# A change to a kernel

A Trainium2 kernel in raw Bass. Each change is traced through the code before it is run; then its result is given, and at the end why.

## The inputs

From the reference program:

~~~python
kernel_name = 'mk_adaln_ffn_d4_seqx_r8_4fa4eb'
~~~

The reference program's inputs, by name, type and shape:

~~~text
x: float32 [64, 32, 512]
cond_128: float32 [64, 128]
fside_S_0: float32 [32]
L0_cond_weight: float32 [32, 8, 9]
L0_cond_c_weight: float32 [32, 128]
L0_ffn_W_org: float32 [512, 512]
L0_ffn_lora_down: float32 [8, 512, 64]
L0_ffn_lora_up: float32 [8, 64, 512]
L0_ffn_lora_keys: float32 [8, 128]
L0_ffn_Wq: float32 [128, 512]
L1_cond_W0: float32 [128, 128]
L1_cond_b0: float32 [128]
L1_cond_W1: float32 [128, 128]
L1_cond_b1: float32 [128]
L1_cond_W2: float32 [128, 8]
L1_cond_b2: float32 [8]
L1_cond_weight: float32 [8, 32, 32, 1]
L1_cond_bias_k: float32 [8, 32]
L1_ffn_A_w: float32 [512, 512]
L1_ffn_B_w: float32 [512, 512]
L1_ffn_Wq_w: float32 [16, 512]
L1_ffn_keys: float32 [64, 16]
L2_cond_weight: float32 [32, 8, 9]
L2_cond_c_weight: float32 [32, 128]
L2_ffn_W: float32 [512, 512]
L2_ffn_b: float32 [512]
L2_ffn_A: float32 [512, 32]
L2_ffn_Bmat: float32 [32, 512]
L2_ffn_LiMEs: float32 [8, 32]
L3_cond_W0: float32 [128, 128]
L3_cond_b0: float32 [128]
L3_cond_W1: float32 [128, 128]
L3_cond_b1: float32 [128]
L3_cond_W2: float32 [128, 8]
L3_cond_b2: float32 [8]
L3_cond_weight: float32 [8, 32, 32, 1]
L3_cond_bias_k: float32 [8, 32]
L3_ffn_W: float32 [512, 512]
L3_ffn_bias: float32 [512]
L3_ffn_A: float32 [16, 16, 512]
L3_ffn_Bf: float32 [16, 512, 16]
L3_ffn_coeffs: float32 [16]
L3_ffn_scales: float32 [16]
~~~

## The kernel

This version passes the check below. Parts that the changes do not touch are left out, as marked.

~~~python
from contextlib import ExitStack
import concourse.bass as bass
from concourse import mybir
ALU = mybir.AluOpType
ACT = mybir.ActivationFunctionType
AX = mybir.AxisListType
F32 = mybir.dt.float32
F32R = mybir.dt.float32r
P = 128
B, S, D = 64, 32, 512
R, M = 4, 128
TB = P // S
NT = B // TB
G = 4
NG = NT // G
GB = G * TB
CG = 4
CO = S // CG
E0 = 8
K1 = 8
E1, RANK1 = 64, 8
Z2, E2 = 32, 8
ZS = 3 * Z2
# ... lines 24 to 30 stand in the diff
    for n in sizes:
        starts.append(starts[-1] + n)
    return starts
C_IDENT, C_BLK, C_FSIDE, C_MB, C_MW2, C_MB2, C_KEYS0, C_LIMES, C_SB, C_E3, C_LO, C_ALL = \
    columns(P, TB, 1, 4, 2 * K1, 2 * K1, E0, ZS, 1, 4, 2)
S_COND, S_CTX, S_MW, S_WQ0, S_SLICE, S_ALL = columns(B, 2 * P, 4 * P, D, R * SLICES)
T_A2T, T_LIMEST, T_WQ1, T_KEYS1, T_MBK, T_ALL = columns(D, E2, D, E1, 2 * S)
def build(nc, t_in, out, scratch, scratch_agg, scratch_bias):
    ctx = ExitStack()
    with ctx:
# ... lines 41 to 45 left out
        WA = [[sb(f"wa{j}_{h}", [P, 4, D], F32R) for h in ("hi", "lo")] for j in range(3)]
        WB_at = -(-nc.sbuf_base // 32) * 32
        WB = [[sb(f"wb{j}_{h}", [P, 4, D], F32R) for h in ("hi", "lo")] for j in range(2)]
        worg, lora_dn, lora_up = WA
        w2, w3 = WA[0], WA[1]
        a1, b1 = WB
        ST_at = -(-nc.sbuf_base // 32) * 32
        ST = [sb(f"st_{h}", [P, G, D], F32R) for h in ("hi", "lo")]
        def over(name, shape, at, room_at, room, dt=F32):
            size = 4
            for n in shape[1:]:
                size *= n
            assert at + size <= room
            return nc.alloc_sbuf_tensor_at(name, shape, dt, offset=room_at + at)
        def over_wb(name, shape, at):
            return over(name, shape, at, WB_at, 4 * 4 * D * 4)
        def over_st(name, shape, at):
            return over(name, shape, at, ST_at, 2 * G * D * 4)
        def over_up(name, shape, at, dt=F32):
            return over(name, shape, WA_ROOM + at, WA_at, 3 * WA_ROOM // 2, dt)
        KB = 1024
        WA_ROOM = 2 * 2 * 4 * D * 4
        raw_dn = over_wb("raw_dn", [P, 4, D], 0)
        KS = 64 + K1
        kernels = over_wb("kernels", [KS, 2, S * S], 8 * KB)
        agg_out = over_wb("agg_out", [B, 2, S * S], 16 * KB)
        raw_up = over_wb("raw_up", [P, 4, D], 24 * KB)
# ... lines 73 to 75 left out
        w3_raw = over_wb("w3_raw", [P, 4, D], 24 * KB)
        setup = over_st("setup", [P, S_ALL], 0)
        setup32 = over_st("setup32", [Z2, T_ALL], 7 * KB)
        hid = over_st("hid", [P, 2, 2, B], 14 * KB + 512)
        a3_raw = over_st("a3_raw", [P, 2, D], 0)
        b3_raw = over_st("b3_raw", [P, 2, D], 4 * KB)
        b3_scaled = over_st("b3_scaled", [P, 2, D], 8 * KB)
        bmat = over_st("bmat", [ZS + 2, D], 12 * KB)
        bmat_t = over_st("bmat_t", [ZS + 2, D], 14 * KB)
# ... lines 85 to 92 left out
        x = sb("x", [P, NT, D])
        raw_org = x[:, NT - G:NT, :]
        F = sb("F", [P, G, D])
        YB_at = [-(-nc.sbuf_base // 32) * 32]
        YB = [[sb(f"y{j}_{h}", [P, R, G * P], F32R) for h in ("hi", "lo")] for j in range(2)]
        Y = YB[0]
        y_all = sb("y_all", [P, R, G * P])
        xf_at = -(-nc.sbuf_base // 32) * 32
        xf = sb("xf", [P, G, TB, M + 2])
# ... lines 102 to 108 stand in the diff
        att = over_y1("att", [B, 2, 96], 4 * KB)
        attR = over_y1("att_r3", [KS, 2, B], 5 * KB, F32R)
        fside = sb("fside", [P, CG])
        agg = sb("agg", [P, NT, S])
        sc_p = sb("sc_p", [GB, E0, 64])
        stage = sb("stage", [P, 2, D])
# ... lines 115 to 117 left out
        ctx_b = sb("ctx_b", [P, 2, CG, B])
        bias_t = sb("bias_t", [P, 2, B])
# ... lines 120 to 122 left out
        bias3 = sb("bias3", [P, D])
        act_table = sb("act_table", [1, 1])
        att_nm = sb("att_nm", [B, 2])
        att_e = sb("att_e", [B, 2, K1])
        att_s = sb("att_s", [B, 2])
        att_r = sb("att_r", [B, 2])
        attT = sb("attT", [KS, 2, B])
# ... lines 130 to 141 left out
        amax_all = sb("amax_all", [P, 2])
        ascale = sb("ascale", [P, 2])
        arecip = sb("arecip", [P, 2])
        lgs = sb("lgs", [P, 4, NT])
        e3w = sb("e3w", [P, 2])
# ... lines 147 to 153 stand in the diff
            xf0_in y0_ps y0_f y0_turned y0_hi y0_lo y_ps y_f y_turned mix_f_act mix_f_dve mix_turned y_hi y_lo ysum_done
            sc0_ps sc0_max sc0_exp sc0_inv coef_p coef_ps coef_sb h_ps h_f h_hi h_lo ff_ps x_new
            stage_hi stage_lo
            sct_ps sct_sb sc1_ps sc1_sb top_a took_a top_b took_b top_neg gate_exp gate_sum gate_ready
            z_ps zg_f zt_ps zt_hi zt_lo
            sl_zero sl_ps sl_sb sl_low z_low z2_sb z2_copies anc_ps anc_sb sl_top sl_diag max_ps max_all anc_eps anc_inv
            lg_step lg_exp lg_sig w_ready wT_ps wT_sb pm_ps zp_ready zp_hi zp_lo ones2_set bm_hi bm_lo bm_m bm_ready delta_ps delta_new
# ... lines 161 to 166 stand in the diff
            return 16 * G * i + 16 * (G * (layer // 2 * NG + 1) - G // 2)
        def mix_bank(i):
            return (1, 0, 1, 2)[i]
        def agg_bank(j, h):
            return (2 + h, 3 * h)[j]
# ... lines 172 to 184 left out
        def _(sp):
            sp.dma_start(stage[:, 0, 0:3 * P], t_in["conv0"]).then_inc(s["conv0_in"], 16)
            xh_dram = t_in["x"].rearrange("(n b) i r m -> n (i r) b m", b=TB)
            for t in range(G):
                if t == G // 2:
                    sp.dma_start(raw_org, t_in["worg"]).then_inc(s["org_in"], 16)
                sp.dma_start(xf[:, t, :, 1:M + 1], xh_dram[t]).then_inc(s["xf_in"] if t >= G // 2 else s["xf0_in"], 16)
            sp.dma_start(setup[:, S_WQ0:S_ALL], t_in["setup"][:, S_WQ0:S_ALL]).then_inc(s["setup2_in"], 16)
            sp.dma_start(setup32[:, :], t_in["setup32"]).then_inc(s["setup2_in"], 16)
            sp.wait_ge(s["kern_zero"], 1)
            for k in range(3):
                sp.dma_start(kernels[32 * k:32 * k + K1, :, :], t_in["kernels"]).then_inc(s["kernels_in"], 16)
# ... lines 197 to 199 left out
            a1_dram = t_in["a1"].rearrange("p (c n) -> p c n", c=4)
# ... lines 201 to 206 left out
            def next_xhat(i):
                sp.wait_ge(s["y_ps"], upto(0, i, G - 1))
                for t in range(G):
                    sp.dma_start(xf[:, t, :, 1:M + 1], xh_dram[bass.ds(i * G + (G + t), 1)].rearrange("a p b m -> (a p) b m"))\
                        .then_inc(s["xf_in"], 16)
            def stage1_in(i, first=False):
                if first:
                    sp.wait_ge(s["conv_w"], 2 * CG)
# ... lines 215 to 233 left out
            with sp.Fori(0, NG - 1) as i:
                sp.wait_ge(s["stage_lo"], i + 2 * NG)
                sp.dma_start(stage[:, 0], w2_dram[:, bass.ds(i, 1), :].rearrange("p a n -> p (a n)")).then_inc(s["w2s_in"], 16)
                for t in range(G):
                    sp.wait_ge(s["x_new"], upto(1, i, t))
# ... lines 239 to 242 left out
            for t in range(G):
                sp.dma_start(xf[:, t, :, 1:M + 1], refill[t]).then_inc(s["xf_in"], 16)
            sp.wait_ge(s["y_ps"], upto(2, 0, G - 1))
            for t in range(G):
                sp.dma_start(xf[:, t, :, 1:M + 1], refill[G + t]).then_inc(s["xf_in"], 16)
            for t in range(G):
                sp.wait_ge(s["x_new"], upto(1, NG - 1, t))
# ... lines 250 to 254 left out
            sp.dma_start(bias3[:, :], t_in["bias3"].broadcast_to((P, D))).then_inc(s["b3_in"], 16)
# ... lines 256 to 258 left out
            with sp.Fori(1, NG - 1) as i:
                sp.wait_ge(s["y_ps"], upto(2, i, G - 1))
                for t in range(G):
                    sp.dma_start(xf[:, t, :, 1:M + 1], refill[bass.ds(i * G + (G + t), 1)].rearrange("a p b m -> (a p) b m"))\
                        .then_inc(s["xf_in"], 16)
            out_tok = out.rearrange("(n b) i r m -> n (b i) (r m)", b=TB)
            with sp.Fori(0, NG) as i:
                for t in range(G):
                    sp.wait_ge(s["x_new"], upto(3, i, t))
# ... lines 268 to 270 left out
        def _(act):
            copy = nc.scalar.activation
            act.dma_start(setup[:, 0:S_WQ0], t_in["setup"][:, 0:S_WQ0]).then_inc(s["setup_in"], 16)
            act.dma_start(cst[:, :], t_in["cst"]).then_inc(s["cst_in"], 16)
            act.wait_ge(s["ones_set"], 1)
            nc.scalar.activation(act_table[:, :], ones[0:1, 0:1], ACT.Gelu).then_inc(s["gelu_table"], 1)
            def conv_y_hi(layer, i, r):
                act.wait_ge(s["y_turned"], upto(layer // 2, i, CG - 1))
                y_hi = Y[0] if layer == 0 else y_of(layer, i)[0]
                copy(y_hi[:, r, :], y_all[:, r, :], ACT.Copy).then_inc(s["y_hi"], 1)
            def first_y_hi(r, half):
                part = slice(half * G * P // 2, (half + 1) * G * P // 2)
                act.wait_ge(s["y_turned"] if half else s["y0_turned"], CG)
                copy(Y[0][:, r, part], y_all[:, r, part], ACT.Copy).then_inc(s["y_hi"] if half else s["y0_hi"], 1)
            def gelu(k):
                for j in range(2):
                    act.wait_ge(s["hid_ps"], 2 * k + 2)
                    copy(hid[:, j, k, :], pb[6][:, (2 * k + j) * B:(2 * k + j + 1) * B], ACT.Gelu,
                         bias=cst[:, C_MB + 2 * j + k:C_MB + 2 * j + k + 1]).then_inc(s["hid_sb"], 1)
            def raw_hi(j, raw, c):
                copy(WA[j][0][:, c], raw[:, c, :], ACT.Copy).then_inc(s["raw_hi"], 1)
            def exp0_of(i):
                act.wait_ge(s["sc0_max"], i + 1)
                copy(sc_e[:, :], pb[0][0:GB, 0:E0], ACT.Exp, bias=sc_nm[:, 0:1], accum_out=sc_s[:, 0:1]).then_inc(s["sc0_exp"], 1)
            def coef_copy(i):
                act.wait_ge(s["coef_ps"], i + 1)
                copy(coef[:, :, :], pb[1][:, 0:4 * GB].rearrange("p (c b) -> p c b", c=4), ACT.Copy).then_inc(s["coef_sb"], 1)
            def h_hi(i):
                for c in range(4):
                    act.wait_ge(s["h_f"], 4 * i + (c + 1))
                    copy(ST[0][:, c], F[:, c], ACT.Copy).then_inc(s["h_hi"], 1)
            def stage_hi(dst, i, slot):
                copy(dst[:, bass.ds(i, 1), :].rearrange("p a n -> p (a n)"), stage[:, slot], ACT.Copy).then_inc(s["stage_hi"], 1)
            def stage1_hi(i):
# ... lines 305 to 310 stand in the diff
                raw_hi(0, raw_org, c)
            for r in range(R):
# ... lines 313 to 328 stand in the diff
            act.wait_ge(s["tables_ps"], 3)
            copy(kq0[:, :, :], pb[0][:, 0:R * E0].rearrange("p (r e) -> p r e", r=R), ACT.Copy,
                 scale=1.0 / (S * float(P) ** 0.5)).then_inc(s["kq0_sb"], 1)
            slices = setup[:, S_SLICE:S_ALL].rearrange("p (r e) -> p r e", r=R)
            copy(slices[:, :, ZS:ZS + E2], pb[0][:, R * E0:R * (E0 + E2)].rearrange("p (r e) -> p r e", r=R), ACT.Copy)\
                .then_inc(s["delta_slice_sb"], 1)
            act.wait_ge(s["kq1_zero"], 1)
            copy(KQ1[:, :, 0:E1], pb[0][:, 64:64 + R * E1].rearrange("p (r e) -> p r e", r=R), ACT.Copy).then_inc(s["kq1_hi"], 1)
            act.wait_ge(s["attT_ps"], 1)
            copy(attT[:, :, :], pb[1][0:KS, 0:2 * B].rearrange("p (j b) -> p j b", j=2), ACT.Copy).then_inc(s["attT_sb"], 1)
            copy(attR[:, :, :], pb[1][0:KS, 0:2 * B].rearrange("p (j b) -> p j b", j=2), ACT.Copy).then_inc(s["att_hi"], 1)
            def agg_copy(j, h):
                act.wait_ge(s["agg_ps"], 2 * j + h + 1)
                copy(agg_out[:, j, h * D:(h + 1) * D], pb[agg_bank(j, h)][0:B, :], ACT.Copy).then_inc(s["agg_sb"], 1)
            exp0_of(0)
            act.wait_ge(s["bias_ps"], 1)
            copy(bias_t[:, :, :], pb[1][:, 4 * B:6 * B].rearrange("p (j n) -> p j n", j=2), ACT.Copy).then_inc(s["bias_sb"], 1)
# ... lines 346 to 354 left out
            copy(SL[:, :, 0:Z2], slices[:, :, 0:Z2], ACT.Copy).then_inc(s["slice_w_hi"], 1)
            copy(SL[:, :, ZS:SLICES], slices[:, :, ZS:SLICES], ACT.Copy).then_inc(s["slice_w_hi"], 1)
            act.wait_ge(s["slice_w_lo"], 2)
            h_hi(0)
            act.wait_ge(s["dn_lo"], 4)
# ... lines 360 to 365 left out
            def slice_copy(i):
# ... lines 367 to 369 left out
                copy(sl_lo[ZS:SLICES, 0:G * P // 2], pb[0][2 * Z2:2 * Z2 + 2 * E2, 1:G * P:2], ACT.Copy).then_inc(s["sl_low"], 1)
                if i:
                    act.wait_ge(s["z2_sb"], i)
                copy(sl_lo[0:Z2, :], pb[0][Z2:2 * Z2, :], ACT.Copy).then_inc(s["z_low"], 1)
            def z2_copy(i):
                act.wait_ge(s["z2_sb"], i + 1)
                group = slice(i * (G * P), (i + 1) * (G * P))
                for k in range(1, 3):
                    copy(z2[k * Z2:(k + 1) * Z2, group], z2[0:Z2, group], ACT.Copy).then_inc(s["z2_copies"], 1)
# ... lines 379 to 384 left out
            def mix_y(layer, i):
                act.wait_ge(s["bias_sb"], 1)
                for b in range(dve_banks(layer), TB):
                    act.wait_ge(s["y_ps"], upto(layer, i, b))
                    if layer == 1 and i == 0:
                        act.wait_ge(s["h_lo"], 4 * (NG - 1) + b + 1)
                    for t in range(G):
                        batch = (i * G + t) * TB + b
                        last = copy(F[:, b, t * P:(t + 1) * P], pb[b][:, t * P:(t + 1) * P], ACT.Identity,
                                    bias=bias_t[:, layer // 2, batch:batch + 1])
                    last.then_inc(s["mix_f_act"], 1)
            def mix_y_hi(layer, i):
                act.wait_ge(s["mix_turned"], upto(layer // 2, i, TB - 1))
                for r in range(R):
                    copy(y_of(layer, i)[0][:, r, :], y_all[:, r, :], ACT.Copy).then_inc(s["y_hi"], 1)
            mix_y(1, 0)
            mix_y_hi(1, 0)
            for i in range(NG):
                act.wait_ge(s["sct_ps"], i + 1)
                for h in range(2):
                    half = slice(h * G * P // 2, (h + 1) * G * P // 2)
                    copy(scT[:, half], pb[0][:, half], ACT.Copy).then_inc(s["sct_sb"], 1)
                for t in range(G):
                    act.wait_ge(s["top_neg"], i + 1)
                    copy(ge[:, t], sc1[:, t], ACT.Exp, bias=g_nm[:, t:t + 1]).then_inc(s["gate_exp"], 1)
                act.wait_ge(s["w2s_in"], 16 * i + 16)
                stage_hi(w2[0], i, 0)
                for t in range(G):
                    act.wait_ge(s["zt_ps"], G * i + (t + 1))
                    copy(ST[0][:, t], pb[t][:, :], ACT.Copy).then_inc(s["zt_hi"], 1)
# ... lines 415 to 425 left out
            act.wait_ge(s["ff_ps"], upto(2, 1, G - 1))
# ... lines 427 to 431 left out
            copy(BM[:, :], bmat[:, :], ACT.Copy).then_inc(s["bm_hi"], 1)
            z2_copy(3)
            act.wait_ge(s["lg_step"], 4)
            copy(lg[:, 3], lg[:, 2], ACT.Exp).then_inc(s["lg_exp"], 1)
            act.wait_ge(s["lg_step"], 8)
            copy(lg[:, 6], lg[:, 5], ACT.Exp, scale=-2.0).then_inc(s["lg_sig"], 1)
            def mix_w_sb(i):
                act.wait_ge(s["wT_ps"], i + 1)
                copy(w2T[:, i], pb[mix_bank(i)][0:E2, :], ACT.Copy).then_inc(s["wT_sb"], 1)
            def zp_hi(i):
# ... lines 442 to 444 left out
                copy(ZP[0:ZS, :], zp[:, i], ACT.Copy).then_inc(s["zp_hi"], 1)
            def w3_hi(c):
                act.wait_ge(s["w3_f"], c + 1)
                copy(w3[0][:, c], w3_raw[:, c], ACT.Copy).then_inc(s["w3_hi"], 1)
# ... lines 449 to 463 left out
                    zp_hi(i + 1)
                mix_y_hi(3, i)
        @block.gpsimd
        def _(pool):
            for j in range(CG):
                per_row = t_in["cst"][j * CO:(j + 1) * CO, C_FSIDE:C_FSIDE + 1].unsqueeze(0).broadcast_to((P // CO, CO, 1))
                pool.dma_start(fside[:, j:j + 1], per_row, allow_slow_non_contiguous=True).then_inc(s["fside_in"], 16)
            nc.gpsimd.memset(SL[:, :, 2 * Z2 + 2 * E2:ZS].bitcast(F32), 0.0).then_inc(s["sl_zero"], 1)
            def lo(dst, v, hi):
                return nc.gpsimd.tensor_tensor(dst, v, hi.bitcast(F32), ALU.subtract)
            def up_lo(c):
                pool.wait_ge(s["raw_hi"], 8 + c + 1)
                lo(lora_up[1][:, c], raw_up[:, c, :], lora_up[0][:, c]).then_inc(s["up_lo"], 1)
            def h_lo(i):
                for c in range(4):
                    pool.wait_ge(s["h_hi"], 4 * i + (c + 1))
                    lo(ST[1][:, c], F[:, c], ST[0][:, c]).then_inc(s["h_lo"], 1)
            def stage_lo(w, i, slot, n):
# ... lines 482 to 488 stand in the diff
                    part = slice(h * D, (h + 1) * D)
                    lo(kern_r[64:KS, j, part], kernels[64:KS, j, part], kern_r[64:KS, j, part]).then_inc(s["kern_lo"], 1)
            pool.wait_ge(s["kern_lo"], 4)
            for c in range(4):
                up_lo(c)
            h_lo(0)
            for j, w in enumerate((a1, b1)):
                stage_lo(w, 0, j, j + 1)
            with pool.Fori(1, NG) as i:
                h_lo(i)
                for j, w in enumerate((a1, b1)):
# ... lines 500 to 508 left out
            def add_bias(i):
                pool.wait_ge(s["y_ps"], upto(3, i, G - 1))
                for t in range(G):
                    nc.gpsimd.tensor_tensor(x_tile(i, t), x_tile(i, t), bias3[:, :], ALU.add).then_inc(s["bias3_added"], 1)
# ... lines 513 to 520 left out
        def _(dve):
            tt, stt, ts = nc.vector.tensor_tensor, nc.vector.scalar_tensor_tensor, nc.vector.tensor_scalar
            nc.vector.memset(ones[:, :], 1.0).then_inc(s["ones_set"], 1)
            nc.vector.memset(KQ1[:, :, :].bitcast(F32), 0.0).then_inc(s["kq1_zero"], 1)
            def conv_w_by_group(k):
                for j in range(CG):
                    rows = slice(32 * j, 32 * j + 32)
                    nc.vector.tensor_copy(conv_w[k][rows, :, :].rearrange("p d (r o) -> p d r o", r=R),
                                          stage[rows, k, 0:3 * P].rearrange("p (d r o) -> p d r o", d=3, r=R)[:, :, :, j * CO:(j + 1) * CO])\
# ... lines 530 to 535 stand in the diff
                   ctx_b[:, layer // 2, j, bass.ds(i * GB, GB)].unsqueeze(2).broadcast_to((P, GB, S)),
                   ALU.add).then_inc(s["y_f"], 1)
            def conv_turn(layer, i, j):
                dve.wait_ge(s["y_f"], upto(layer // 2, i, j))
                nc.vector.transpose(y_all.rearrange("p r (n j o) -> p j n r o", n=GB, j=CG)[:, j], F[:, j]).then_inc(s["y_turned"], 1)
            def conv_y_lo(layer, i, r):
                dve.wait_ge(s["y_hi"], upto(layer, i, r))
                y_hi, y_lo = Y if layer == 0 else y_of(layer, i)
                tt(y_lo[:, r, :], y_all[:, r, :], y_hi[:, r, :].bitcast(F32), ALU.subtract).then_inc(s["y_lo"], 1)
            def sum_rows(r):
                nc.vector.reduce_sum(ysum[:, r, :], y_all[:, r, :].rearrange("p (n o) -> p n o", n=GB), AX.X).then_inc(s["ysum_done"], 1)
            def add_to_x(layer, i, t, scale=None):
                dve.wait_ge(s["ff_ps"], upto(layer, i, t))
# ... lines 549 to 551 left out
                if scale:
                    stt(xt, pb[4 + t][:, :], scale, xt, ALU.mult, ALU.add).then_inc(s["x_new"], 1)
                else:
                    tt(xt, pb[4 + t][:, :], xt, ALU.add).then_inc(s["x_new"], 1)
            def softmax0(i):
# ... lines 557 to 561 left out
                ts(sc_p[:, :, :], sc_e[:, :].unsqueeze(2).broadcast_to((GB, E0, 64)), sc_r[:, 0:1], None, ALU.mult).then_inc(s["coef_p"], 1)
            def experts0(i):
                dve.wait_ge(s["coef_sb"], i + 1)
                for c in range(4):
                    dve.wait_ge(s["h_ps"], 4 * i + (c + 1))
                    tt(F[:, c].rearrange("p (b o) -> p b o", b=GB), pb[(c + 2) % 4][:, :].rearrange("p (b o) -> p b o", b=GB),
                       coef[:, c, :].unsqueeze(2).broadcast_to((P, GB, S)), ALU.mult).then_inc(s["h_f"], 1)
            def conv0_y_next(i):
                for j in range(CG):
                    dve.wait_ge(s["h_lo"], 4 * i + (j + 1))
                    conv_y(0, i + 1, j)
# ... lines 573 to 585 stand in the diff
                part = slice(half * G * P // 2, (half + 1) * G * P // 2)
                dve.wait_ge(s["y_ps"] if half else s["y0_ps"], j + 1)
                tt(F[:, j, part].rearrange("p (n m) -> p n m", n=HB), pb[j][:, part].rearrange("p (n m) -> p n m", n=HB),
                   ctx_b[:, 0, j, half * HB:(half + 1) * HB].unsqueeze(2).broadcast_to((P, HB, S)),
                   ALU.add).then_inc(s["y_f"] if half else s["y0_f"], 1)
            def first_turn(j, half):
                part = slice(half * G * P // 2, (half + 1) * G * P // 2)
                dve.wait_ge(s["y_f"] if half else s["y0_f"], j + 1)
                nc.vector.transpose(y_all[:, :, part].rearrange("p r (n j o) -> p j n r o", n=HB, j=CG)[:, j], F[:, j, part])\
                    .then_inc(s["y_turned"] if half else s["y0_turned"], 1)
            def first_y_lo(r, half):
                part = slice(half * G * P // 2, (half + 1) * G * P // 2)
                dve.wait_ge(s["y_hi"] if half else s["y0_hi"], r + 1)
                tt(Y[1][:, r, part], y_all[:, r, part], Y[0][:, r, part].bitcast(F32), ALU.subtract)\
                    .then_inc(s["y_lo"] if half else s["y0_lo"], 1)
            def org_lo(c):
                dve.wait_ge(s["raw_hi"], c + 1)
                tt(worg[1][:, c], raw_org[:, c, :], worg[0][:, c].bitcast(F32), ALU.subtract).then_inc(s["org_lo"], 1)
            def dn_lo(c):
# ... lines 605 to 610 stand in the diff
                    first_turn(j, half)
                if half == 0:
                    org_lo(0)
                for r in range(R):
                    first_y_lo(r, half)
                    if half == 0 and r < R - 1:
# ... lines 617 to 619 left out
            for j in range(2):
                nc.vector.reduce_max(att_nm[:, j:j + 1], pb[6][0:B, 4 * B + j * K1:4 * B + (j + 1) * K1], AX.X, negate=True)\
                    .then_inc(s["att_max"], 1)
            for r in range(R):
                sum_rows(r)
            for j in range(2):
                dve.wait_ge(s["att_exp"], j + 1)
                nc.vector.reciprocal(att_r[:, j:j + 1], att_s[:, j:j + 1]).then_inc(s["att_inv"], 1)
            for j in range(2):
# ... lines 629 to 635 stand in the diff
               ALU.subtract).then_inc(s["kq1_lo"], 1)
# ... lines 637 to 642 stand in the diff
            slices_f = setup[:, S_SLICE:S_ALL].rearrange("p (r e) -> p r e", r=R)
            tt(SL[:, :, Z2:2 * Z2], slices_f[:, :, 0:Z2], SL[:, :, 0:Z2].bitcast(F32), ALU.subtract).then_inc(s["slice_w_lo"], 1)
            tt(SL[:, :, 2 * Z2:2 * Z2 + 2 * E2], slices_f[:, :, ZS:SLICES], SL[:, :, ZS:SLICES].bitcast(F32),
               ALU.subtract).then_inc(s["slice_w_lo"], 1)
            dve.wait_ge(s["conv2_in"], 16)
            conv_w_by_group(1)
            tt(e3w[:, :], cst[:, C_E3:C_E3 + 2], cst[:, C_E3 + 2:C_E3 + 4], ALU.mult).then_inc(s["e3_ready"], 1)
            experts0(0)
            dve.wait_ge(s["x_in"], 16 * NG)
            with dve.Fori(1, NG) as i:
                conv0_y_next(i - 1)
                for j in range(CG):
# ... lines 655 to 667 left out
            def mix_y(layer, i):
                dve.wait_ge(s["bias_sb"], 1)
                for b in range(dve_banks(layer)):
                    dve.wait_ge(s["y_ps"], upto(layer, i, b))
                    if layer == 1 and i == 0:
                        dve.wait_ge(s["h_lo"], 4 * (NG - 1) + b + 1)
                    tt(F[:, b].rearrange("p (t n) -> p t n", t=G), pb[b][:, :].rearrange("p (t n) -> p t n", t=G),
                       bias_t[:, layer // 2, i * GB:(i + 1) * GB].rearrange("p (t b) -> p t b", t=G)[:, :, b:b + 1]
                       .broadcast_to((P, G, P)), ALU.add).then_inc(s["mix_f_dve"], 1)
            def mix_turn(layer, i, banks=range(TB)):
                dve.wait_ge(s["y_hi"], upto(layer, i, 0) - 1)
# ... lines 679 to 684 left out
            def mix_y_lo(layer, i, phases=range(R)):
                y_hi, y_lo = y_of(layer, i)
                for r in phases:
                    dve.wait_ge(s["y_hi"], upto(layer, i, r))
                    tt(y_lo[:, r, :], y_all[:, r, :], y_hi[:, r, :].bitcast(F32), ALU.subtract).then_inc(s["y_lo"], 1)
# ... lines 690 to 696 left out
            def layer1(i):
                group_no = i + 1
                tile_no = [G * i + (t + 1) for t in range(G)]
                def zt_lo(t):
                    dve.wait_ge(s["zt_hi"], tile_no[t])
                    tt(ST[1][:, t], pb[t][:, :], ST[0][:, t].bitcast(F32), ALU.subtract).then_inc(s["zt_lo"], 1)
# ... lines 703 to 709 left out
                ts(g_nm[:, :].unsqueeze(2), top[:, :, 0, 0:1], -1.0, None, ALU.mult).then_inc(s["top_neg"], 1)
# ... lines 711 to 728 left out
                for t in range(G):
                    if t == G - 1:
                        zt_lo(0)
                    dve.wait_ge(s["z_ps"], tile_no[t])
# ... lines 733 to 739 left out
                if i == NG - 1:
                    for j in range(CG):
                        conv_y(2, 0, j)
                    dve.wait_ge(s["y_hi"], 2 * NT)
# ... lines 744 to 757 left out
            def spread_max():
                dve.wait_ge(s["sl_top"], NG)
                tt(sl_diag[ZS:SLICES, :].rearrange("p (i e) -> p i e", i=NG),
                   cst[ZS:SLICES, ZS:SLICES].unsqueeze(1).broadcast_to((2 * E2, NG, 2 * E2)),
                   sl_top[ZS:SLICES, :].unsqueeze(2).broadcast_to((2 * E2, NG, 2 * E2)), ALU.mult).then_inc(s["sl_diag"], 1)
# ... lines 763 to 767 left out
            def slices(i):
# ... lines 769 to 771 left out
                stt(sl_ring[ZS:SLICES, :].rearrange("p (j two) -> p j two", two=2), pairs(pb[0][ZS:SLICES, 1:G * P:2]),
                    cst[ZS:SLICES, C_SB:C_SB + 1], pairs(sl_lo[ZS:SLICES, 0:G * P // 2]), ALU.add, ALU.add).then_inc(s["sl_sb"], 1)
                dve.wait_ge(s["z_low"], i + 1)
                tt(z2[0:Z2, i * (G * P):(i + 1) * (G * P)], pb[0][0:Z2, :], sl_lo[0:Z2, :], ALU.add).then_inc(s["z2_sb"], 1)
# ... lines 776 to 786 left out
            def conv2_turn(i):
                dve.wait_ge(s["y_hi"], upto(2, i - 1, R - 1))
# ... lines 789 to 847 left out
            def w3_sum(c):
                dve.wait_ge(s["w3_ps"], c + 1)
                tt(w3_raw[:, c], pb[w3_bank(c)][:, :], w3_raw[:, c], ALU.add).then_inc(s["w3_f"], 1)
# ... lines 851 to 872 left out
            tt(lg[:, 0], lg[:, 7], per_tile(lgs[:, 3]), ALU.mult).then_inc(s["w_ready"], 1)
# ... lines 874 to 877 left out
            def zp_lo(i):
                dve.wait_ge(s["zp_hi"], i + 1)
                tt(ZP[Z2:2 * Z2, :], zp[Z2:2 * Z2, i], ZP[Z2:2 * Z2, :].bitcast(F32), ALU.subtract).then_inc(s["zp_lo"], 1)
            def add_delta(i, t):
                dve.wait_ge(s["delta_ps"], G * i + (t + 1))
                xt = x_tile(i, t)
                tt(xt, pb[t][:, :], xt, ALU.add).then_inc(s["delta_new"], 1)
# ... lines 885 to 924 left out
        def _(pe):
            mm = nc.tensor.matmul
            def mm3(out, lh, ll, rh, rl, first, last):
                mm(out, lh, rh, start=first, stop=False, skip_group_check=True)
                mm(out, lh, rl, start=False, stop=False, skip_group_check=True)
                return mm(out, ll, rh, start=False, stop=last, skip_group_check=True)
            def conv(layer, i):
                w = conv_w[layer // 2]
                for d in range(3):
                    for j in range(CG):
                        rows = slice(32 * j, 32 * j + 32)
                        for q in range(M // 32):
                            last = mm(pb[j][32 * q:32 * q + 32, :].rearrange("p (t b m) -> p t b m", t=G, b=TB), w[rows, d, :],
                                      xf[rows, :, :, d + 32 * q:d + 32 * q + 32], start=(d == 0), stop=(d == 2),
                                      tile_position=(32 * j, 32 * q), skip_group_check=True)
                        if d == 2:
                            last.then_inc(s["y_ps"], 1)
            def first_conv(half):
                w, t0 = conv_w[0], half * G // 2
                for d in range(3):
                    for j in range(CG):
                        rows = slice(32 * j, 32 * j + 32)
                        for q in range(M // 32):
                            last = mm(pb[j][32 * q:32 * q + 32, half * G * P // 2:(half + 1) * G * P // 2]
                                      .rearrange("p (t b m) -> p t b m", t=G // 2, b=TB), w[rows, d, :],
                                      xf[rows, t0:t0 + G // 2, :, d + 32 * q:d + 32 * q + 32], start=(d == 0), stop=(d == 2),
                                      tile_position=(32 * j, 32 * q), skip_group_check=True)
                        if d == 2:
                            last.then_inc(s["y_ps"] if half else s["y0_ps"], 1)
            def bank_read(layer, i, t):
                pe.wait_ge(s["x_new"], upto(layer, i, t) - G)
            def from_y(layer, i, t, w, last_group=True, phases=range(R)):
                y_hi, y_lo = Y if layer == 0 else y_of(layer, i)
                for r in phases:
                    if t == 0:
                        pe.wait_ge(s["y_hi"], upto(layer, i, r))
                        pe.wait_ge(s["y_lo"], upto(layer, i, r))
                    last = mm3(pb[4 + t][:, :], y_hi[:, r, t * P:(t + 1) * P], y_lo[:, r, t * P:(t + 1) * P],
                               w[0][:, r, :], w[1][:, r, :], r == 0, last_group and r == R - 1)
                return last
            def scores0(i):
                pe.wait_ge(s["ysum_done"], upto(0, i, G - 1))
                for r in range(R):
                    last = mm(pb[0][0:GB, 0:E0], ysum[:, r, :], kq0[:, r, :], start=(r == 0), stop=(r == R - 1), skip_group_check=True)
# ... lines 969 to 995 left out
            def up0_and_next(i):
                pe.wait_ge(s["xf_in"], xf_bytes(0, i + 1))
# ... lines 998 to 1001 left out
                up0_part_of(i, 1)
                for t in range(G):
                    up0_last(i, t)
            pe.wait_ge(s["kq1_zero"], 1)
            for _ in range(WARM_UP):
# ... lines 1007 to 1020 stand in the diff
                    mm(pb[6][:, (2 * k + j) * B:(2 * k + j + 1) * B], setup[:, w:w + P], condT if k == 0 else hid[:, j, 0, :],
                       start=(j == 0), stop=True, skip_group_check=True).then_inc(s["hid_ps"], 1)
            def tables(part):
                for r in range(R):
                    if part == 0:
                        last = mm(pb[0][:, r * E0:(r + 1) * E0], setup[:, S_WQ0 + r * M:S_WQ0 + (r + 1) * M], cst[:, C_KEYS0:C_KEYS0 + E0],
                                  start=(r == 0), stop=True, skip_group_check=True)
                    elif part == 1:
                        last = mm(pb[0][:, 32 + r * E2:32 + (r + 1) * E2], setup32[:, T_A2T + r * M:T_A2T + (r + 1) * M],
                                  setup32[:, T_LIMEST:T_LIMEST + E2], start=False, stop=True, skip_group_check=True)
                    else:
                        last = mm(pb[0][:, 64 + r * E1:64 + (r + 1) * E1], setup32[0:16, T_WQ1 + r * M:T_WQ1 + (r + 1) * M],
                                  setup32[0:16, T_KEYS1:T_KEYS1 + E1], start=False, stop=True, skip_group_check=True)
                last.then_inc(s["tables_ps"], 1)
            pe.wait_ge(s["conv_w"], CG)
            pe.wait_ge(s["border_set"], 1)
# ... lines 1037 to 1042 stand in the diff
            pe.wait_ge(s["y0_f"], CG)
            first_conv(1)
            def first_from_y(t, r):
                pe.wait_ge(s["y_hi"] if t >= G // 2 else s["y0_hi"], r + 1)
                pe.wait_ge(s["y_lo"] if t >= G // 2 else s["y0_lo"], r + 1)
# ... lines 1048 to 1059 left out
            pe.wait_ge(s["ones_set"], 1)
            for j in range(2):
                att_ps = pb[6][0:B, 4 * B + j * K1:4 * B + (j + 1) * K1]
                mm(att_ps, hid[:, j, 1, :], cst[:, C_MW2 + j * K1:C_MW2 + (j + 1) * K1], start=(j == 0), stop=False, skip_group_check=True)
                last = mm(att_ps, ones[0:1, 0:B], cst[0:1, C_MB2 + j * K1:C_MB2 + (j + 1) * K1], start=False, stop=True, skip_group_check=True)
            last.then_inc(s["att_ps"], 1)
            pe.wait_ge(s["setup2_in"], 32)
# ... lines 1067 to 1073 stand in the diff
                    tables(2)
            pe.wait_ge(s["att_max"], 2)
            pe.wait_ge(s["att_exp"], 2)
            first_from_y(2, 0)
            pe.wait_ge(s["att_ready"], 2)
            for j in range(2):
                last = nc.tensor.transpose(pb[1][0:KS, j * B:(j + 1) * B], att[:, j, 0:KS], ident[0:B, 0:B])
# ... lines 1081 to 1089 left out
            for j in range(2):
                for q in range(M // 32):
                    last = mm(pb[1][32 * q:32 * q + 32, (4 + j) * B:(5 + j) * B], setup32[0:K1, T_MBK + j * S:T_MBK + (j + 1) * S],
                              attT[0:K1, j, :], start=(j == 0), stop=True, tile_position=(0, 32 * q), skip_group_check=True)
            last.then_inc(s["bias_ps"], 1)
            def mix_kernels(j):
                for h in range(2):
                    mm(pb[agg_bank(j, h)][0:B, :], attR[:, j, :], kern_r[:, j, h * D:(h + 1) * D], start=True, stop=True)\
                        .then_inc(s["agg_ps"], 1)
            pe.wait_ge(s["y_f"], CG)
# ... lines 1100 to 1104 left out
            pe.wait_ge(s["dn_lo"], 4)
# ... lines 1106 to 1118 left out
            def layer0(i):
                for t in range(G - 1):
                    bank_read(0, i, t)
                    from_y(0, i, t, worg, last_group=False)
                scores0(i)
                bank_read(0, i, G - 1)
                from_y(0, i, 3, worg, last_group=False, phases=range(R - 1))
                pe.wait_ge(s["coef_p"], i + 1)
                from_y(0, i, 3, worg, last_group=False, phases=range(R - 1, R))
# ... lines 1128 to 1133 left out
            def mix(layer, i):
                for t in range(G):
                    for b in range(TB):
                        rows = slice(S * b, S * b + S)
                        for q in range(M // 32):
                            last = mm(pb[b][32 * q:32 * q + 32, t * P:(t + 1) * P].rearrange("p (r m) -> p r m", r=R),
                                      agg[rows, i * G + t, :],
                                      x[rows, i * G + t, :].rearrange("p (r q m) -> p q r m", r=R, q=M // 32)[:, q],
                                      start=True, stop=True, tile_position=(S * b, 32 * q), skip_group_check=True)
# ... lines 1143 to 1151 left out
                up0_last(NG - 1, t)
            def turn_z(i, t):
                pe.wait_ge(s["zg_f"], G * i + (t + 1))
                for c in range(4):
                    last = nc.tensor.transpose(pb[t][:, c * P:(c + 1) * P], F[:, t, c * P:(c + 1) * P], ident)
# ... lines 1157 to 1183 stand in the diff
                        turn_z(i, 3)
                    if t == 2:
                        pe.wait_ge(s["zt_lo"], G * (i + 1))
                        if i < NG - 1:
                            pe.wait_ge(s["x_new"], upto(0, i + 1, G - 1))
                            mix(1, i + 1)
                        else:
                            pe.wait_ge(s["conv_w"], 2 * CG)
                            pe.wait_ge(s["xf_in"], xf_bytes(2, 0))
# ... lines 1193 to 1203 left out
            def apply_w2(i, t, phases=range(R)):
                bank_read(2, i, t)
                last = from_y(2, i, t, w2, phases=phases)
                if phases[-1] == R - 1:
                    last.then_inc(s["ff_ps"], 1)
            def slices(i):
                y_hi, y_lo = y_of(2, i)
                if i:
                    pe.wait_ge(s["z2_sb"], i)
                for r in range(R):
                    pe.wait_ge(s["y_hi"], upto(2, i, r))
                    pe.wait_ge(s["y_lo"], upto(2, i, r))
                    mm(pb[0][0:SLICES, :], SL[:, r, :], y_hi[:, r, :], start=(r == 0), stop=False, skip_group_check=True)
                    last = mm(pb[0][0:SLICES, :], SL[:, r, :], y_lo[:, r, :], start=False, stop=(r == R - 1), skip_group_check=True)
# ... lines 1218 to 1226 left out
            def conv2(i):
                pe.wait_ge(s["z2_sb"], i)
                pe.wait_ge(s["anc_sb"], i)
                pe.wait_ge(s["xf_in"], xf_bytes(2, i))
                conv(2, i)
            slices(0)
            apply_w2(0, 0, phases=range(3))
            anchors(0)
            apply_w2(0, 0, phases=range(3, 4))
# ... lines 1236 to 1239 left out
            apply_w2(1, 0, phases=range(3))
            anchors(1)
            apply_w2(1, 0, phases=range(3, 4))
# ... lines 1243 to 1245 left out
            pe.wait_ge(s["y_turned"], upto(1, 2, CG - 1))
            pe.wait_ge(s["xf_in"], xf_bytes(2, 3))
            conv(2, 3)
            apply_w2(1, 3)
            pe.wait_ge(s["y_f"], upto(1, 3, CG - 1))
            slices(2)
            apply_w2(2, 0, phases=range(3))
            anchors(2)
            apply_w2(2, 0, phases=range(3, 4))
            slices(3)
            apply_w2(2, 1, phases=range(3))
            anchors(3)
            apply_w2(2, 1, phases=range(3, 4))
            pe.wait_ge(s["sl_diag"], 1)
            mm(pb[2][:, 0:NG * 2 * E2], ones[ZS:SLICES, :], sl_diag[ZS:SLICES, :], start=True, stop=True).then_inc(s["max_ps"], 1)
# ... lines 1261 to 1276 left out
            def mix_limes(i):
                pe.wait_ge(s["wT_sb"], i + 1)
                mm(pb[limes_bank(i)][0:ZS, :], cst[0:E2, C_LIMES:C_LIMES + ZS], w2T[:, i, :], start=True, stop=True).then_inc(s["pm_ps"], 1)
            def deltas(i):
                pe.wait_ge(s["zp_hi"], i + 1)
                pe.wait_ge(s["zp_lo"], i + 1)
                for t in range(G):
                    mm(pb[t][:, :], ZP[:, t * P:(t + 1) * P], BM[:, :], start=True, stop=True).then_inc(s["delta_ps"], 1)
# ... lines 1285 to 1312 left out
            pe.wait_ge(s["mix_turned"], upto(1, 0, TB - 1))
# ... lines 1314 to 1320 left out
            for i in range(NG):
# ... lines 1322 to 1331 left out
                if i < NG - 2:
                    pe.wait_ge(s["mix_turned"], upto(1, i + 1, TB - 1))
                    deltas(i + 2)
                apply_w3(i, 3)
def kernel(**inputs):
# ... lines 1337 to 1358 left out
        for at, v in parts:
# ... lines 1360 to 1383 left out
    setup = pack(P, S_ALL,
# ... lines 1385 to 1427 left out
~~~

## The check

Each version is built for the chip and then run in the instruction-level simulator with its race detector on. The run must end, and the outputs must be finite and agree with the reference within bounds. A version can fail by a data race, a semaphore race, a deadlock, NaN or inf, wrong values, a read of memory that it has not written, or a refusal by the build. The simulator fills memory that was never written with NaN and refuses most reads of bytes that still belong to an earlier tile.

## Change 1, to the kernel above

~~~diff
--- before.py
+++ after.py
@@ -24,7 +24,7 @@
 SLICES = ZS + 2 * E2
 EPS = 1e-6
 WARM_UP = 8
-KEEP_UP = 4
+KEEP_UP = 2
 TAKEN = -3.0e38
 def columns(*sizes):
     starts = [0]
@@ -102,7 +102,7 @@
         ZP = over("zp_r", [ZS + 2, G * P], 0, xf_at, G * D * 4, F32R)
         BM = over("bmat_r", [ZS + 2, D], 2 * KB, xf_at, G * D * 4, F32R)
         conv_w = [sb(f"conv{j}", [P, 3, R * CO]) for j in range(2)]
-        ctx_w = over("ctx_w", [P, 2, CG, R * CO], 2 * 4 * G * P * R, YB_at[0], 4 * 4 * G * P * R)
+        ctx_w = over("ctx_w", [P, 2, CG, P], 2 * 4 * G * P * R, YB_at[0], 4 * 4 * G * P * R)
         def over_y1(name, shape, at, dt=F32):
             return over(name, shape, 2 * 4 * G * P * R + at, YB_at[0], 4 * 4 * G * P * R, dt)
         kern_r = over_y1("kern_r", [KS, 2, S * S], 8 * KB, F32R)
@@ -147,7 +147,7 @@
         pb = [ctx.enter_context(nc.psum_tensor(f"bank{i}", [P, D], F32)) for i in range(8)]
         NAMES = """cst_in setup_in setup2_in kernels_in conv0_in conv2_in org_in dn_in up_in x_in stage_in w2s_in
             agg_stored agg_in out_done spill_done b3_in
-            ones_set border_set kq1_zero conv_w ctx_w ctx_ps ctx_ready xf_in fside_in
+            ones_set border_set kq1_zero conv_w ctx_w ctx_w2 ctx_ps ctx_ps2 ctx_ready ctx_ready2 xf_in fside_in
             tables_ps kq0_sb kq1_hi kq1_lo delta_slice_sb slice_w_hi slice_w_lo bias3_added gelu_table
             hid_ps hid_sb att_ps att_max att_exp att_inv att_ready attT_ps attT_sb att_zero kern_zero kern_hi kern_lo att_hi att_lo
             bias_ps bias_sb agg_ps agg_sb org_lo raw_hi dn_lo up_lo
@@ -161,6 +161,9 @@
             e3_ready b3_ready w3_ps w3_f w3_hi w3_lo""".split()
         s = {n: sem(n) for n in NAMES}
         block = ctx.enter_context(nc.Block())
+        def ctx_cols(k):
+            return setup[:, S_CTX + k * P:S_CTX + k * P + CG * CO].rearrange("p (j o) -> p j o", j=CG).unsqueeze(2)\
+                .broadcast_to((P, CG, P // CO, CO))
         def upto(layer, i, t):
             return G * i + (layer * NT + t + 1)
         def xf_bytes(layer, i):
@@ -305,6 +308,8 @@
                 act.wait_ge(s["stage_in"], 32 * i + 32)
                 stage_hi(a1[0], i, 0)
                 stage_hi(b1[0], i, 1)
+            act.wait_ge(s["setup_in"], 16)
+            copy(ctx_w[:, 1].rearrange("p j (c o) -> p j c o", o=CO), ctx_cols(1), ACT.Copy).then_inc(s["ctx_w2"], 1)
             act.wait_ge(s["cst_in"], 16)
             act.wait_ge(s["org_in"], 16)
             for c in range(4):
@@ -313,16 +318,16 @@
                 first_y_hi(r, 0)
             gelu(0)
             gelu(1)
+            act.wait_ge(s["kernels_in"], 48)
+            for j in range(2):
+                for h in range(2):
+                    copy(kern_r[:, j, h * D:(h + 1) * D], kernels[:, j, h * D:(h + 1) * D], ACT.Copy).then_inc(s["kern_hi"], 1)
             for r in range(R):
                 first_y_hi(r, 1)
             for j in range(2):
                 act.wait_ge(s["att_max"], 2)
                 copy(att_e[:, j, :], pb[6][0:B, 4 * B + j * K1:4 * B + (j + 1) * K1], ACT.Exp, bias=att_nm[:, j:j + 1],
                      accum_out=att_s[:, j:j + 1]).then_inc(s["att_exp"], 1)
-            act.wait_ge(s["kernels_in"], 48)
-            for j in range(2):
-                for h in range(2):
-                    copy(kern_r[:, j, h * D:(h + 1) * D], kernels[:, j, h * D:(h + 1) * D], ACT.Copy).then_inc(s["kern_hi"], 1)
             act.wait_ge(s["dn_in"], 16)
             for c in range(4):
                 raw_hi(1, raw_dn, c)
@@ -482,7 +487,6 @@
                 pool.wait_ge(s["stage_hi"], n)
                 lo(w[1][:, bass.ds(i, 1), :].rearrange("p a n -> p (a n)"), stage[:, slot],
                    w[0][:, bass.ds(i, 1), :].rearrange("p a n -> p (a n)")).then_inc(s["stage_lo"], 1)
-            nc.gpsimd.memset(kernels[:, :, :], 0.0).then_inc(s["kern_zero"], 1)
             for j in range(2):
                 for h in range(2):
                     pool.wait_ge(s["kern_hi"], 2 * j + h + 1)
@@ -530,6 +534,7 @@
                         .then_inc(s["conv_w"], 1)
             nc.vector.memset(xf[:, :, :, 0:M + 2:M + 1], 0.0).then_inc(s["border_set"], 1)
             nc.vector.memset(att[:, :, :], 0.0).then_inc(s["att_zero"], 1)
+            nc.vector.memset(kernels[:, :, :], 0.0).then_inc(s["kern_zero"], 1)
             def conv_y(layer, i, j):
                 dve.wait_ge(s["y_ps"], upto(layer, i, j))
                 tt(F[:, j].rearrange("p (n m) -> p n m", n=GB), pb[j][:, :].rearrange("p (n m) -> p n m", n=GB),
@@ -573,13 +578,13 @@
             dve.wait_ge(s["conv0_in"], 16)
             conv_w_by_group(0)
             dve.wait_ge(s["setup_in"], 16)
-            for k in range(2):
-                nc.vector.tensor_copy(ctx_w[:, k].rearrange("p j (r o) -> p j r o", r=R),
-                                      setup[:, S_CTX + k * P:S_CTX + (k + 1) * P].rearrange("p (r j o) -> p j r o", r=R, j=CG)).then_inc(s["ctx_w"], 1)
+            nc.vector.tensor_copy(ctx_w[:, 0].rearrange("p j (c o) -> p j c o", o=CO), ctx_cols(0)).then_inc(s["ctx_w"], 1)
+            def context(k, ready):
+                tt(ctx_b[:, k], pb[7][:, k * CG * B:(k + 1) * CG * B].rearrange("p (j n) -> p j n", j=CG),
+                   fside[:, :].unsqueeze(2).broadcast_to((P, CG, B)), ALU.add).then_inc(ready, 1)
             dve.wait_ge(s["fside_in"], 16 * CG)
             dve.wait_ge(s["ctx_ps"], 1)
-            tt(ctx_b[:, :, :, :], pb[7][:, :].rearrange("p (k j n) -> p k j n", k=2, j=CG),
-               fside[:, :].unsqueeze(1).unsqueeze(3).broadcast_to((P, 2, CG, B)), ALU.add).then_inc(s["ctx_ready"], 1)
+            context(0, s["ctx_ready"])
             dve.wait_ge(s["ctx_ready"], 1)
             HB = GB // 2
             def first_y(j, half):
@@ -605,6 +610,9 @@
                 dve.wait_ge(s["raw_hi"], 4 + c + 1)
                 tt(lora_dn[1][:, c], raw_dn[:, c, :], lora_dn[0][:, c].bitcast(F32), ALU.subtract).then_inc(s["dn_lo"], 1)
             for half in range(2):
+                if half:
+                    dve.wait_ge(s["ctx_ps2"], 1)
+                    context(1, s["ctx_ready2"])
                 for j in range(CG):
                     first_y(j, half)
                 for j in range(CG):
@@ -629,7 +637,7 @@
                 dve.wait_ge(s["att_inv"], j + 1)
                 ts(att[:, j, :].rearrange("b (k e) -> b k e", k=3)[:, :, 0:K1], att_e[:, j, :].unsqueeze(1).broadcast_to((B, 3, K1)),
                    att_r[:, j:j + 1], None, ALU.mult).then_inc(s["att_ready"], 1)
-            for c in range(4):
+            for c in range(2):
                 dn_lo(c)
             dve.wait_ge(s["kq1_hi"], 1)
             tt(KQ1[:, :, E1:2 * E1], pb[0][:, 64:64 + R * E1].rearrange("p (r e) -> p r e", r=R), KQ1[:, :, 0:E1].bitcast(F32),
@@ -637,6 +645,8 @@
             dve.wait_ge(s["attT_sb"], 1)
             dve.wait_ge(s["att_hi"], 1)
             tt(attR[32:32 + K1, :, :], attT[32:32 + K1, :, :], attR[32:32 + K1, :, :].bitcast(F32), ALU.subtract).then_inc(s["att_lo"], 1)
+            for c in range(2, 4):
+                dn_lo(c)
             softmax0(0)
             dve.wait_ge(s["slice_w_hi"], 2)
             dve.wait_ge(s["sl_zero"], 1)
@@ -1007,14 +1017,13 @@
                 mm(pb[3][:, :], KQ1[:, 0, :], KQ1[:, :, :].rearrange("p r e -> p (r e)"), start=True, stop=True)
             pe.wait_ge(s["setup_in"], 16)
             condT = setup[:, S_COND:S_COND + B]
-            pe.wait_ge(s["ctx_w"], 2)
-            for k in range(2):
+            def context(k, done):
                 for j in range(CG):
                     at = k * CG + j
-                    for q in range(M // 32):
-                        last = mm(pb[7][32 * q:32 * q + 32, at * B:(at + 1) * B], ctx_w[:, k, j, :],
-                                  condT, start=(at == 0), stop=True, tile_position=(0, 32 * q), skip_group_check=True)
-            last.then_inc(s["ctx_ps"], 1)
+                    last = mm(pb[7][:, at * B:(at + 1) * B], ctx_w[:, k, j, :], condT, start=(at == 0), stop=True, skip_group_check=True)
+                last.then_inc(done, 1)
+            pe.wait_ge(s["ctx_w"], 1)
+            context(0, s["ctx_ps"])
             def hidden(k):
                 for j in range(2):
                     w = S_MW + (2 * j + k) * P
@@ -1037,6 +1046,8 @@
             pe.wait_ge(s["xf0_in"], 16 * (G // 2))
             first_conv(0)
             hidden(0)
+            pe.wait_ge(s["ctx_w2"], 1)
+            context(1, s["ctx_ps2"])
             for _ in range(KEEP_UP):
                 mm(pb[4][:, :], KQ1[:, 0, :], KQ1[:, :, :].rearrange("p r e -> p (r e)"), start=True, stop=True)
             pe.wait_ge(s["xf_in"], xf_bytes(0, 0))
@@ -1067,7 +1078,7 @@
             pe.wait_ge(s["y_f"], 1)
             tables(0)
             tables(1)
-            pe.wait_ge(s["ctx_ready"], 1)
+            pe.wait_ge(s["ctx_ready2"], 1)
             for r in range(R):
                 first_from_y(3, r)
                 if r == 1:
@@ -1157,27 +1168,29 @@
                 last.then_inc(s["zt_ps"], 1)
             pe.wait_ge(s["stage_lo"], 2 * NG)
             def layer1(i):
-                bank_read(1, i, 0)
-                from_y(1, i, 0, a1).then_inc(s["z_ps"], 1)
                 for r in range(R):
+                    pe.wait_ge(s["y_hi"], upto(1, i, r))
+                    pe.wait_ge(s["y_lo"], upto(1, i, r))
                     mm(pb[0][:, :], KQ1[:, r, :], Y[0][:, r, :], start=(r == 0), stop=False, skip_group_check=True)
                     last = mm(pb[0][:, :], KQ1[:, r, :], Y[1][:, r, :], start=False, stop=(r == R - 1), skip_group_check=True)
                 last.then_inc(s["sct_ps"], 1)
-                bank_read(1, i, 1)
-                from_y(1, i, 1, a1, phases=range(2))
+                bank_read(1, i, 0)
+                from_y(1, i, 0, a1, phases=range(2))
                 for t in range(G):
                     if t % 2 == 0:
                         pe.wait_ge(s["sct_sb"], 2 * i + (t // 2 + 1))
                     last = nc.tensor.transpose(pb[1][:, t * P:(t + 1) * P], scT[:, t * P:(t + 1) * P], ident)
                 last.then_inc(s["sc1_ps"], 1)
-                from_y(1, i, 1, a1, phases=range(2, R)).then_inc(s["z_ps"], 1)
+                from_y(1, i, 0, a1, phases=range(2, R)).then_inc(s["z_ps"], 1)
+                bank_read(1, i, 1)
+                from_y(1, i, 1, a1).then_inc(s["z_ps"], 1)
                 bank_read(1, i, 2)
                 from_y(1, i, 2, a1).then_inc(s["z_ps"], 1)
                 bank_read(1, i, 3)
                 from_y(1, i, 3, a1, phases=range(R - 1))
                 turn_z(i, 0)
+                turn_z(i, 1)
                 from_y(1, i, 3, a1, phases=range(R - 1, R)).then_inc(s["z_ps"], 1)
-                turn_z(i, 1)
                 turn_z(i, 2)
                 for t in range(G):
                     if t == 1:
~~~

### Trace

**Step 1, hunks in order.**
- `KEEP_UP` goes from 4 to 2: filler matmuls into `pb[4]`.
- `ctx_w` grows from `[P,2,CG,32]` to `[P,2,CG,128]`, laid over the second half of YB.
- Semaphores `ctx_w2`, `ctx_ps2`, `ctx_ready2` are added.
- `ctx_cols(k)` reads 32 columns of `setup` and broadcasts them 16 times.
- ACT copies `ctx_w[:, 1]` after `setup_in`.
- ACT's `kern_r` copies move before `first_y_hi(r, 1)`.
- The `kernels` memset moves from GpSimd to DVE.
- DVE builds `ctx_w[:, 0]` only, and adds the context in two parts from `pb[7]`.
- DVE's `dn_lo` is split 2 and 2 around `att_lo`.
- PE's `context(k, done)` writes 128-row outputs into `pb[7]`, k=0 early and k=1 after `hidden(0)`.
- PE's wait before `first_from_y(3, r)` becomes `ctx_ready2`.
- `layer1` moves the `sct` scores to the front, and moves `turn_z(i, 1)` earlier.

**Step 2, does the larger `ctx_w` overlap a neighbour?** Its offset is 2·4·4·128·4 = 16384, the start of YB[1]. Its size is 2·4·128·4 = 4096 bytes. `att` starts at 4 KB of that half, `attR` at 5 KB and `kern_r` at 8 KB. The printed neighbours begin exactly at or beyond its end.

**Step 3, are the shapes and values kept?** `ctx_cols` gives (128, 4, 16, 8), and `"p j (c o) -> p j c o"` with o=8 gives the same. Output partition 8c+o now receives column 8j+o for every c. The old layout took column 32r+8j+o for partition 32q+8r+o. The two agree only if the packed columns repeat over r. The packing is left out. The side bias `fside` is built from `cst[j*CO:(j+1)*CO]` broadcast over `P // CO`, independent of r, which fits a per-channel context. This leans towards agreement but is not closed by a printed line.

**Step 4, who writes `ctx_w` before PE reads it?** k=0: DVE waits `setup_in`, copies and increments `ctx_w` to 1; PE waits 1. k=1: ACT waits `setup_in` ≥ 16, copies and increments `ctx_w2`; PE waits 1. S_CTX lies at columns 64 to 319, below S_WQ0 = 832, inside the ACT-issued DMA. Both parts are written in time.

**Step 5, accumulation bits in `pb[7]`.** `start=(at == 0)` is true once, on a 128-partition output, so it clears the bank's bits in all four quadrants. Columns for at = 1 to 7 find clear bits and overwrite, including at = 4 to 7 issued later. No printed write to `pb[7]` falls between: `first_conv(0)` uses banks 0 to 3, `hidden(0)` bank 6. The values are right if nothing else touches the bank at the same time.

**Step 6, does anything touch `pb[7]` while `context(1)` writes it?** After `context(0, s["ctx_ps"])`, DVE waits `fside_in` ≥ 64 and `ctx_ps` ≥ 1, then runs `tt(ctx_b[:, 0], pb[7][:, 0:256] ...)` and increments `ctx_ready`. PE writes `pb[7][:, 256:512]` in `context(1, s["ctx_ps2"])`. PE's waits in between are `conv_w` ≥ 4, `border_set` ≥ 1, `xf0_in` ≥ 32 and `ctx_w2` ≥ 1.

- `conv_w` comes from `conv_w_by_group(0)`, earlier on DVE than the context add.
- `border_set` is earlier still.
- `xf0_in` comes from SP's DMAs.
- `ctx_w2` comes from ACT, whose only preceding waits are `ones_set` and `setup_in`.

None follows `ctx_ready`. `first_conv(0)` and `hidden(0)` contain no wait in the printed bodies. So DVE's read may still be held on `fside_in` when PE reaches `context(1)`.

**Step 7, do disjoint columns make that harmless?** The read covers columns 0 to 255 on all partitions, the writes 256 to 511 on all partitions, in one bank. The Trainium skill, in its PSUM page, says that a TensorE write and a VectorE access on the same bank and quadrant at once raise a collision even at disjoint columns, and that the guard must go by bank and quadrant, not address. All four quadrants are shared here. In the old code both contexts were written before `ctx_ps`, so the single read followed every write. The split removed that, and the replaced wait `ctx_ready2` sits far later, before `first_from_y(3, r)`. The pair is unordered.

**Step 8, the second read.** DVE's `context(1, ...)` waits `ctx_ps2`, so it follows PE's writes. PE's next `pb[7]` write, `first_from_y(3, 0)`, waits `ctx_ready2`. This end is guarded.

**Step 9, the moved memset and kernel copies.** DVE's memset increments `kern_zero` to 1; SP waits 1 and loads three times; ACT waits `kernels_in` ≥ 48. GpSimd's `kern_lo` loop still waits `kern_hi` per part. DVE reaches the memset without waiting on anything that follows ACT's copies, so no cycle forms. `kern_r` at 8 to 16 KB misses `ctx_w`.

**Step 10, the `dn_lo` split.** `raw_hi` values 5 to 8 come from ACT before `kq0`. PE's `wait_ge(s["dn_lo"], 4)` stands after the attention transposes, `bias_ps` and the wait on `y_f`, so `attT_sb` does not depend on `dn_lo` in the printed lines. PE lines 1081 to 1089 are left out. No cycle is visible.

**Step 11, `layer1`.** For i=0, r=0 PE now waits `y_hi` and `y_lo` ≥ upto(1,0,0) before the `sct` matmul. Those conversions follow the reads of the mix banks, so `pb[0]` is drained. `z_ps` still rises once per tile in order 0 to 3. `turn_z(i, 1)` needs `zg_f` ≥ 4i+2. DVE's loop reaches t=1 needing only `z_ps` for tiles 0 and 1, both already issued; it waits for tile 3 only at t=3. The same holds at i=2 and i=3. No deadlock appears.

**Step 12, weighing.** The one fault followed to the end is Step 6: on `pb[7]`, a DVE read and PE writes with no semaphore between them. It lies early in the kernel, before any output. Uncertainty remains over whether the detector judges disjoint columns by bank, and over the unseen packing of Step 3, which would give wrong values. The forecast is a PSUM bank conflict reported as a data race.

Verdict before the run: it fails with a data race (chance of passing: 27 in 100).

### Result

The version failed with a data race.

~~~text
PsumBankConflict: PSUM bank conflict (core 0): DVE READ(bank7) and the earlier PE WRITE(bank7) both use PSUM bank 7, partitions 0-31, and nothing orders them: the earlier instruction is PE instruction #66 and engine DVE is only synchronized with PE instructions through #12.
Prior Instruction I-2143 :  PE Matmult out=[dt.float32@bank7_set+448:[[512, 128], [1, 64]]] in=[dt.float32@setup_57_set:[[1792, 128], [1, 64]], dt.float32@ctx_w_78_set+896:[[1024, 128], [1, 128]]] start_tensor_calc=False stop_tensor_calc=True tile_size=(128, 128) tile_position=(0, 0)  update:S[ctx_ps2]++1
Current Instruction I-1053 : DVE TensorTensor wait:S[ctx_ps]>=1 out=[dt.float32@ctx_b_set:[[512, 128], [1, 256]]] in=[dt.float32@bank7_set:[[512, 128], [1, 256]], dt.float32@fside_set:[[4, 128], [1, 4], [0, 64]]] op=AluOpType.add  update:S[ctx_ready]++1
~~~

## Trying a fix

Steps 6 and 7 found this fault. PE instruction #66 is the last matmul of `context(1)`, into `bank7_set+448`. DVE's `context(0)` read waits only for `ctx_ps`, so through PE #12. PE must therefore wait for `ctx_ready` before `context(1)`.

~~~diff
--- before.py
+++ after.py
@@ -1048,4 +1048,5 @@
             hidden(0)
             pe.wait_ge(s["ctx_w2"], 1)
+            pe.wait_ge(s["ctx_ready"], 1)
             context(1, s["ctx_ps2"])
             for _ in range(KEEP_UP):
~~~

The new wait puts DVE's read of `pb[7]` before every matmul of `context(1)`. No cycle forms: `ctx_ready` needs only `fside_in` and `ctx_ps`, and PE gives `ctx_ps` earlier. DVE's second read still follows `ctx_ps2`, and the next printed PE write waits for `ctx_ready2`. The remaining risk is a hidden fault in `layer1`, the moved kernel copies, or the unseen packing behind `ctx_cols`. Chance of passing: 84 in 100.

The patched version failed with a data race.

~~~text
RaceCondition: Serialization hazard (Pool instruction with Q7 core 4 writing SBUF partitions 64-79 then Pool instruction with Q7 core 0 writing SBUF partitions 64-79): the earlier instruction is Pool instruction #9 and engine Pool is only synchronized with Pool instructions through #4 when the current instruction issues; two Q7 cores both reading, or both writing, the same 16 SBUF partitions at the same time can corrupt data and hang the Pool engine (seen on trn2 hardware). Make the Pool engine wait for the earlier instruction's completion before it issues the current one.
Earlier instruction:
I-875 :  PL Memset out=[dt.float32@slice_w_set+80:[[448, 128], [112, 4], [1, 16]]] mode=Const constant=0  update:S[sl_zero]++1
Current instruction:
[cut]
~~~

### A second try, on top of the first

The first fault is gone, and one that it hid now shows. `I-875`, Pool #9, is the `SL` memset over 128 partitions, so its core 4 writes partitions 64-79. The current instruction is cut; it is likely the first `lo(kern_r[64:KS, ...])`, which starts at partition 64, so its core 0 writes there. Pool is synchronized only through #4. Formerly the `kernels` memset followed on Pool, and `kern_zero`, `kernels_in` and `kern_hi` led its completion back to Pool. The change moved that memset to DVE, so this chain no longer covers Pool's work. Pool must wait for its own `sl_zero` before the loop, which leaves the memset on DVE. After the loop, `kern_lo` at 4 already guards `up_lo`, which starts at partition 0.

~~~diff
--- before.py
+++ after.py
@@ -488,4 +488,5 @@
                 lo(w[1][:, bass.ds(i, 1), :].rearrange("p a n -> p (a n)"), stage[:, slot],
                    w[0][:, bass.ds(i, 1), :].rearrange("p a n -> p (a n)")).then_inc(s["stage_lo"], 1)
+            pool.wait_ge(s["sl_zero"], 1)
             for j in range(2):
                 for h in range(2):
~~~

The wait makes Pool see the `SL` memset complete before any `lo` on `kern_r`, so cores 4 and 0 cannot write partitions 64-79 together. `sl_zero` rises to 1 by that memset alone in the printed code, and the memset waits for nothing, so no deadlock can come of it. The remaining risk is a later fault in `layer1` or in the values from `ctx_cols`. Chance of passing: 84 in 100.

The patched version passed the check.

The run confirms both waits together in the simulator. The first try ran the `ctx_ready` wait alone on the change; the `sl_zero` wait was not run alone, and the patched version was not run on a chip. The patch cures both faults and gives up the overlap of `context(1)` with DVE's first context add. The `ctx_ready` wait could also stand before that on `ctx_w2`. "waits only for `ctx_ps`": the read also waits for `fside_in`. "needs only `fside_in` and `ctx_ps`": `conv0_in` and `setup_in` precede it on DVE.

## Why change 1 failed

The first rule is that bank and quadrant count, not columns; it comes from the PSUM page of the Trainium skill. Before the change one `ctx_ps` followed all the context writes, so the single read came after them.

The second rule is that program order on Pool is no barrier between its Q7 cores, as the skill's GPSIMD page says. In a compute instruction the cores are counted from the operand's start partition, so two instructions with different start partitions can put two cores on the same partitions. Where both read, or both write, those partitions, a wait that covers the first one's completion, directly or through other engines, or an explicit drain has to stand between them.

A chip would be harmed by the first fault when the accesses overlap in time: the PSUM page reports `PSUM_COLLISION`, status 1004, and mostly wrong data for colliding readers, even at disjoint columns. The changed version was not run on a chip.

The trace in hindsight. Steps 6 and 7 decided the first fault. Step 9 followed the moved memset for its data and for cycles, but not for the order that it had given Pool's earlier `SL` memset. That was the second fault, which the first one hid.

The first result settles Step 12's doubt whether the detector judges by bank: it does. Step 3 rested on the left-out packing; the patched version keeps the same `ctx_cols` layout and passes, so its values agree in the simulator. Steps 10 and 11 leaned on omitted DVE and PE lines; the patched version shows no deadlock there.

To carry over. When one PSUM fill and its read are split into two halves of the same bank, check that the second half's matmuls and the other engine's read of the first half are ordered, either way round, wherever they share a quadrant, even at disjoint columns. When an instruction moves to another engine, check which earlier work on the old engine its semaphore chain had ordered.
